# A change to a kernel

A Trainium2 kernel in raw Bass. Each change is traced through the code before it is run; then its result is given, and at the end why.

## The inputs

From the reference program:

~~~python
kernel_name = 'mk_conv_preact_d4_conv_nhwc256_r4_734199'
~~~

The reference program's inputs, by name, type and shape:

~~~text
x: float32 [8, 32, 32, 64]
L0_conv_wg: float32 [3, 3, 64]
L0_conv_wg1: float32 [3, 3, 64]
L0_conv_g_gamma: float32 [64]
L0_conv_g_beta: float32 [64]
L0_conv_g_mean: float32 [64]
L0_conv_g_var: float32 [64]
L0_conv_g1_gamma: float32 [64]
L0_conv_g1_beta: float32 [64]
L0_conv_g1_mean: float32 [64]
L0_conv_g1_var: float32 [64]
L0_conv_out_gamma: float32 [64]
L0_conv_out_beta: float32 [64]
L0_conv_out_mean: float32 [64]
L0_conv_out_var: float32 [64]
L1_conv_kernel: float32 [3, 3, 64, 64]
L1_conv_bias: float32 [64]
L2_conv_ln_g: float32 [64]
L2_conv_ln_b: float32 [64]
L2_conv_in_proj_w: float32 [256, 64]
L2_conv_conv_w: float32 [128, 4]
L2_conv_conv_b: float32 [128]
L2_conv_x_proj_w: float32 [36, 128]
L2_conv_dt_proj_w: float32 [128, 4]
L2_conv_dt_proj_b: float32 [128]
L2_conv_A_log: float32 [128, 16]
L2_conv_D: float32 [128]
L2_conv_out_proj_w: float32 [64, 128]
L2_conv_proj_w: float32 [64, 64]
L2_conv_proj_b: float32 [64]
L2_conv_skip_scale: float32 [1]
~~~

## The kernel

This version passes the check below. Parts that the changes do not touch are left out, as marked.

~~~python
import concourse.bass as bass
from concourse import mybir
from contextlib import ExitStack
fp32 = mybir.dt.float32
bf16 = mybir.dt.bfloat16
ALU = mybir.AluOpType
ACT = mybir.ActivationFunctionType
AX = mybir.AxisListType
B, H, W, C = 8, 32, 32, 64
PAIRS = B // 2
HALVES = PAIRS // 2
L = H * W
P = 128
# ... lines 14 to 16 left out
D_STATE = 16
STEPS = 5
OFF_PE = 3
PE_TAPS = [9 * w + tap for w in range(2) for tap in range(OFF_PE, 9)]
FRAME = (H + 2) * (W + 2)
GN_EPS, BN_EPS, LN_EPS = 1e-5, 1e-3, 1e-5
DT = 0.2
# ... lines 24 to 33 left out
def fused_blocks(nc, x, vec, mats, conv_w, in_w, xbc_w, xdt_w, dtp_w, out_w, proj_w, out):
    ctx = ExitStack()
    with ctx:
        def sb(name, cols, dt=fp32, parts=P):
            return ctx.enter_context(nc.sbuf_tensor(name, [parts, cols], dt))
        sems = {}
        def S(name):
            if name not in sems:
                sems[name] = ctx.enter_context(nc.semaphore("s_" + name))
            return sems[name]
        xres = [sb(f"xres{k}", L) for k in range(2)]
        vecs = sb("vecs", NVEC + 32)
        mat = sb("mat", len(MAT) * P)
        convw = sb("convw", 9 * P)
        inw = sb("inw", 8 * C)
        xbcw = sb("xbcw", 96)
        xbc2 = sb("xbc2", P)
        dtw = sb("dtw", P)
        xdtw = sb("xdtw", P, parts=4)
        dtpw = sb("dtpw", P, parts=4)
        outw = sb("outw", C)
        projw = sb("projw", P)
        skipI = sb("skipI", P)
        diagD = sb("diagD", P)
# ... lines 58 to 63 stand in the diff
        sel = ctx.enter_context(nc.sbuf_tensor("sel", [96, BANK], bf16))
        def mt(name):
            return mat[:, M[name] * P:(M[name] + 1) * P]
        def vc(name):
            return vecs[:, V[name]:V[name] + 1]
        ident = mt("ident")
        PS = [ctx.enter_context(nc.psum_tensor(f"ps{i}", [P, 2 * BANK], fp32)) for i in range(4)]
        ROWS34 = (H + 2) * W
        stage0 = [("fz", FRAME), ("fr", FRAME), ("hw", H * (W + 2)), ("X", ROWS34), ("Y", ROWS34)]
        stage0 += [(n, L) for n in ["XY", "sden", "R", "Dc", "Kx", "Ky", "g", "g1", "G", "G1", "Pmx", "Pmy", "P0", "Pe", "Sc"]]
        later = [("cfz", FRAME), ("XNC", L), ("SZ", 2 * L), ("DL", 2 * L), ("DU", 2 * L), ("XS", 2 * L), ("BCS", L), ("BT", L // 2)]
        later += [(n, L) for n in ["W0", "W1", "W2", "W3", "W4", "W5", "R1", "X2"]]
        arena_cols = max(sum(n for _, n in stage0), sum(n for _, n in later))
        A, D = [], []
        for k in range(2):
# ... lines 79 to 90 left out
            d["TB"] = d["BCS"][:, 0:L // 2] if k else d["BCS"][:, L // 2:L]
            at = sum(n for _, n in later[:6])
            d["DA2"] = arena[:, at + L // 2:at + L // 2 + L]
# ... lines 94 to 98 left out
        F = [{"X2": D[k]["X2"]} for k in range(2)]
        for name, at in [("SQ", ("DL", 1)), ("XN", ("DU", 0)), ("V1", ("DU", 1)), ("X3", ("XS", 0)),
                         ("T1", ("XS", 1)), ("A2", ("DL", 0)), ("T2", ("DL", 1)), ("OT", None)]:
            F[0][name] = D[0][at[0]][:, at[1] * L:at[1] * L + L] if at else D[0]["R1"]
# ... lines 103 to 109 stand in the diff
        ROWS = sb("ROWS", L)[:, :]
        TB = [ROWS, D[1]["R1"]]
# ... lines 112 to 119 left out
        rows = nc.dram_tensor("c_rows", [2, 2 * D_STATE, L], fp32, kind="Internal").ap()
        block = ctx.enter_context(nc.Block())
        def img(t):
            return t[:, 0:L].rearrange("p (h w) -> p h w", h=H)
# ... lines 124 to 175 left out
        def den_ps(h, k):
            return PS[0] if h > 0 and k == 0 else PS[2 * k + 1]
# ... lines 178 to 196 left out
        def plain(eng):
            eng.sem_inc(S("waited"), 1)
# ... lines 199 to 201 left out
        def load_x(eng, h, k):
            for b in range(2):
                dst = xres[k][:, :].rearrange("p (k b c) -> p b k c", b=2, c=C)[:, b]
                eng.dma_start(dst, x_pix[4 * h + 2 * k + b]).then_inc(S("next_x" if h else f"loaded{k}"), 16)
        out_v = out.rearrange("b l (kb kq) c -> b kq l kb c", kq=4)
        def store_quarter(eng, h, k, kq):
            src = F[k]["OT"][32 * kq:32 * kq + 32, :].rearrange("l (kb b c) -> l kb b c", b=2, c=C)
            for b in range(2):
                eng.dma_start(out_v[4 * h + 2 * k + b][kq], src[:, :, b]).then_inc(S(f"stored{k}"), 16)
        @block.sync
        def _(sp):
            for name in PRIMED:
                sp.sem_inc(S(name), 1)
            sp.dma_start(vecs[:, :], vec).then_inc(S("vecs"), 16)
            sp.dma_start(mat[:, :], mats).then_inc(S("mats"), 16)
            for dst, src in [(convw[:, :], conv_w), (inw[:, :], in_w), (xbcw[:, :], xbc_w), (xdtw[:, :], xdt_w), (dtpw[:, :], dtp_w),
                             (outw[:, :], out_w), (projw[:, :], proj_w)]:
                sp.dma_start(dst, src).then_inc(S("weights"), 16)
            def store_rows(h, k):
                sp.wait_ge(S("kept_c"), 2 * h + k + 1)
                sp.dma_start(rows[k], rows_of(k)[32:64, :]).then_inc(S(f"rows{k}"), 16)
            def c_row(h, s):
                j = s // D_STATE
                if s % (2 * D_STATE) == 0:
                    sp.wait_ge(S(f"rows{j // 2}"), 16 * h + 16)
                if s >= 4:
                    sp.wait_ge(S("hc"), SCANS * h + s - 3)
                row = rows[j // 2, D_STATE * (j % 2) + s % D_STATE, :]
                sp.dma_start(CB[s % 4][:, :], row.partition_broadcast(P)).then_inc(S(f"c{s % 4}"), 16)
            def roll_by_dma(dst, src, up):
# ... lines 232 to 250 stand in the diff
                c_row(h, 1)
                sp.wait_ge(S("xs1"), 2 * h + 2)
                plain(sp)
# ... lines 254 to 256 left out
                if h + 1 < HALVES:
                    for k in range(2):
                        sp.wait_ge(S("X2"), 2 * h + k + 1)
                        plain(sp)
                        load_x(sp, h + 1, k)
                for s in range(4, SCANS):
# ... lines 263 to 269 stand in the diff
        @block.gpsimd
        def _(pool):
# ... lines 272 to 274 left out
            pool.wait_ge(S("setup"), 3)
            tt(par[:, 6:9], par[:, 6:9], cpow[:, 0:3], ALU.pow).then_inc(S("bn_rstd"), 1)
# ... lines 277 to 282 left out
            def relu_part(h, j):
                pool.wait_ge(S("sp"), 4 * h + j + 1)
# ... lines 285 to 296 left out
            def source(h, k):
                a = A[k]
                pool.wait_ge(S("a_P0"), 2 * h + k + 1)
                pool.wait_ge(S("a_Pm"), 2 * h + k + 1)
                tt(img(a["Sc"]), img(a["Sc"]), frm(a["fz"])[:, 1:33, 1:33], ALU.mult).then_inc(S("a_Sc"), 1)
# ... lines 302 to 308 stand in the diff
                load_x(pool, 0, k)
            for k in range(2):
# ... lines 311 to 314 left out
            tt(plus, top, bottom, ALU.add).then_inc(S("bn_rstd"), 1)
# ... lines 316 to 321 left out
            tt(plus, plus, middle_row, ALU.add).then_inc(S("bn_rstd"), 1)
            for h in range(HALVES):
# ... lines 324 to 329 left out
                with pool.Fori(0, STEPS) as t:
                    for k in range(2):
# ... lines 332 to 337 stand in the diff
                        pool.wait_ge(S(f"a{k}_x"), 2 * it + 1)
                        tt(a["G1"][:, :], a["R"], a["XY"], ALU.add).then_inc(S(f"a{k}_x"), 1)
# ... lines 340 to 366 left out
        def _(pe):
# ... lines 368 to 372 left out
            pe.wait_ge(S("setup"), 3 + len(PE_TAPS) + 1)
# ... lines 374 to 377 left out
            def group_mean(t, h, g, k):
                pe.wait_ge(S(f"group{k}"), g_stats(h, g))
                mm(g_ps(h, g, k)[:, 0:2], mt("group_mean"), t["ag"][:, 0:2], start=True, stop=True).then_inc(S(f"gmean{k}"), 1)
            def project(ps, w, src):
                for n in range(2):
                    last = mm(half(ps, n)[0:w.shape[1], :], w, half(src, n), start=True, stop=True)
                return last
# ... lines 385 to 405 left out
            def divergence(h, k):
# ... lines 407 to 412 left out
                g, ps = img(a["g"]), img(PS[2 * k])
                for n in range(2):
                    r = slice(HB * n, HB * n + HB)
                    mm(ps[:, r, :], mt("roll_diff"), img(a["g1"])[:, r, :], start=True, stop=False)
                    mm(ps[:, r, 0:31], ident, g[:, r, 1:32], start=False, stop=False)
                    mm(ps[:, r, 31:32], ident, g[:, r, 0:1], start=False, stop=False)
# ... lines 419 to 436 stand in the diff
                    pe.wait_ge(S("bn_rstd"), 7)
                pe.wait_ge(S("c_v"), 8 * h + 4 * k + i + 1)
# ... lines 439 to 464 left out
            def dt_proj(h, k, b):
                i = 2 * h + b
                pe.wait_ge(S(f"xs{k}"), i + 1)
                project(x_ps(k, b), dtw[:, :], D[k]["XS"][:, b * L:b * L + L]).then_inc(S(f"dt{k}"), 1)
            def bc_proj(h, k):
                pe.wait_ge(S("par"), 2)
# ... lines 471 to 511 left out
            def sum_of(h, s):
                j, first = s // D_STATE, s % D_STATE == 0
# ... lines 514 to 540 left out
            def xn2_channels(h, k):
                pe.wait_ge(S("xn2"), 2 * h + k + 1)
                transposes(F[k]["XN"], final_ps(h, k)).then_inc(S("xn2T"), 1)
            def last_proj(h, k):
                pe.wait_ge(S("v1"), 2 * h + k + 1)
                project(PS[2], projw[:, :], F[k]["V1"]).then_inc(S("proj"), 1)
            def x3_pixels(h, k):
# ... lines 548 to 550 left out
                transposes(F[k]["X3"], pixel_ps(h, k)).then_inc(S("n3T"), 1)
# ... lines 552 to 556 left out
            def a2_pixels(h, k):
                pe.wait_ge(S("a2"), 2 * h + k + 1)
                transposes(F[k]["A2"], pixel_ps(h, k)).then_inc(S("a2T"), 1)
# ... lines 560 to 580 left out
            for h in range(HALVES):
                if h == 0:
# ... lines 583 to 585 left out
                    depthwise(h, 1, 0, 0)
                    depthwise(h, 1, 0, 1)
# ... lines 588 to 594 stand in the diff
                    depthwise(h, 0, 1, 1)
                    xn2_channels(h - 1, 1)
# ... lines 597 to 604 left out
                    depthwise(h, 1, 1, 1)
                    a2_pixels(h - 1, 1)
# ... lines 607 to 613 stand in the diff
                        it = STEPS * h + t
                        mix = PS[2 * k]
# ... lines 616 to 620 left out
                        for name, count, mname, src in [("c", 2 * it + 1, "roll_up", "Pmy"), ("c", 2 * it + 2, "roll_down", "sden"),
                                                        ("e", it + 1, "ident", "X")]:
                            pe.wait_ge(S(f"a{k}_{name}"), count)
                            for n in range(2):
                                last = mm(half(mix, n), mt(mname), half(a[src], n), start=False, stop=(name == "e"), skip_group_check=True)
# ... lines 626 to 788 left out
            for n in range(2):
                pe.wait_ge(S("v1"), 2 * HALVES + n)
                mm(half(PS[2], n), projw[:, :], half(F[1]["V1"], n), start=True, stop=True).then_inc(S("proj"), 1)
# ... lines 792 to 801 left out
            for n, name, count in [(0, "t2", 2 * HALVES), (1, "end_t2", 1)]:
                pe.wait_ge(S(name), count)
                mm(half(PS[3], n), mt("dct"), half(F[1]["T2"], n), start=False, stop=True, skip_group_check=True)\
                    .then_inc(S("final"), 1)
        @block.scalar
        def _(act):
            def av(out_, in_, func, scale=1.0, bias=0.0, accum_out=None):
                return nc.scalar.activation(out_, in_, func, bias=bias, scale=scale, accum_out=accum_out)
# ... lines 810 to 812 left out
            act.wait_ge(S("dtw"), 1)
            av(dtw[:, :], PS[3][:, 0:P], ACT.Identity).then_inc(S("dtw"), 1)
# ... lines 815 to 821 stand in the diff
                    act.wait_ge(S("mo"), 2 * h - 1 + k)
                fr = frm(a["fr"])
                gnorm(a, fr[:, 1:33, 1:33], img(xres[k]), h, 0, k).then_inc(S(f"a{k}_fri"), 1)
                act.wait_ge(S(f"a{k}_fri"), 4 * h + 1)
                av(fr[:, 1:33, 0:1], fr[:, 1:33, 2:3], ACT.Identity).then_inc(S(f"a{k}_fri"), 1)
                av(fr[:, 1:33, 33:34], fr[:, 1:33, 31:32], ACT.Identity).then_inc(S(f"a{k}_fri"), 1)
                act.wait_ge(S(f"a{k}_fri"), 4 * h + 3)
                av(fr[:, 0:1, :], fr[:, 2:3, :], ACT.Identity)
                av(fr[:, 33:34, :], fr[:, 31:32, :], ACT.Identity).then_inc(S(f"a{k}_fri"), 1)
                gnorm(a, wrapped(a["hw"])[:, :, 1:33], img(xres[k]), h, 0, k).then_inc(S(f"a{k}_h"), 1)
            def first_tap(h, k, w):
# ... lines 833 to 839 left out
                        act.wait_ge(S("a0_gg1"), 2 * h + 2)
                else:
# ... lines 842 to 859 stand in the diff
                t = A[k]["g1" if w == 0 else "g"]
                c = 2 - 2 * w
                act.wait_ge(S(f"a_conv{w}"), 2 * h + k + 1)
                av(t, conv_ps(h, k, w)[:, :], ACT.Relu, par[:, c:c + 1], par[:, c + 1:c + 2]).then_inc(S(f"a{k}_gg1"), 1)
            def from_D(h, k):
                a = A[k]
                act.wait_ge(S("a_D"), 2 * h + k + 1)
                if h > 0 and k == 0:
                    act.wait_ge(S("stored0"), 128 * h)
                ins = av(a["P0"], a["Dc"], ACT.Identity, 2.0, -1.0)
                if k == 1:
                    ins.then_inc(S("a_P0"), 1)
                else:
                    av(a["Sc"], a["Dc"], ACT.Identity, 2 * DT).then_inc(S("a_P0"), 1)
# ... lines 874 to 878 left out
            def field(k):
                hc = wrapped(A[k]["hw"])[:, :, 1:33]
                av(img(PS[2 * k + 1]), hc, ACT.Identity).then_inc(S(f"a{k}_act"), 1)
            def seed(h, k):
                if k == 0:
                    act.wait_ge(S("a_Sc"), h + 1)
                else:
                    act.wait_ge(S("a_Sc1"), h + 1)
                av(PS[2 * k][:, :], A[k]["Sc"], ACT.Identity).then_inc(S(f"a{k}_act"), 1)
# ... lines 888 to 892 left out
            def square(h, k, g):
                act.wait_ge(S(["n2T", "mo"][g]), 2 * h + k + 1)
                av([D, F][g][k]["SQ"], (PS[2] if g == 1 else PS[2 * k])[:, :], ACT.Square).then_inc(S("csq"), 1)
            def layer_scale(h, k):
                act.wait_ge(S("xnT"), 2 * h + k + 1)
                av(D[k]["XNC"], PS[2 * k + 1][:, :], ACT.Identity, vc("ln_g"), vc("ln_b")).then_inc(S("xnc"), 1)
            def silu_x(h, k, b):
                i = 2 * h + b
                act.wait_ge(S(f"cconv{k}"), 4 * i + 4)
                av(D[k]["XS"][:, b * L:b * L + L], D[k]["XI"], ACT.Silu, 1.0, vc("m_conv_b")).then_inc(S(f"xs{k}"), 1)
            def abs_x(h, k, b):
                d, i, cols = D[k], 2 * h + b, slice(b * L, b * L + L)
# ... lines 905 to 909 left out
            def ln_of(h, j):
                act.wait_ge(S("sp"), 4 * h + j + 1)
                av(UU[j], UU[j], ACT.Ln).then_inc(S("ln"), 1)
            def silu_z(h, k, b):
                act.wait_ge(S(f"z{k}"), 2 * h + b + 1)
                av(D[k]["SZ"][:, b * L:b * L + L], z_ps(k, b)[:, :], ACT.Silu).then_inc(S(f"sz{k}"), 1)
# ... lines 916 to 963 left out
            def copy_x3(h, k):
                act.wait_ge(S("n3T"), 2 * h + k + 1)
                av(F[k]["T1"], pixel_ps(h, k)[:, :], ACT.Identity).then_inc(S("t1"), 1)
# ... lines 967 to 972 left out
            def copy_a2(h, k):
                act.wait_ge(S("a2T"), 2 * h + k + 1)
                av(F[k]["T2"], pixel_ps(h, k)[:, :], ACT.Identity).then_inc(S("t2"), 1)
            def copy_out(h, k):
                act.wait_ge(S("final"), 2 * h + k + 1)
                cols = slice(0, BANK if last_tail(h, k) else L)
                av(F[k]["OT"][:, cols], final_ps(h, k)[:, cols], ACT.Identity).then_inc(S("ot"), 1)
# ... lines 980 to 982 left out
            def small_variance(h, k):
                v = D[k]["v"]
                act.wait_ge(S(f"lstep{k}"), 2 * h + 2)
                av(v[:, :], v[:, :], ACT.Identity, 1.0 / C, par[:, 12:13]).then_inc(S("lvar"), 1)
            def keep_x_sums(h, k):
# ... lines 988 to 993 left out
                act.sem_inc(S(f"group{k}"), 1)
            def x3_sums(h, k):
                ag = D[k]["ag"]
                act.wait_ge(S("X3"), 2 * h + k + 1)
                av(F[k]["A2"], F[k]["X3"], ACT.Square, accum_out=ag[:, 1:2]).then_inc(S(f"gstep{k}"), 1)
                act.wait_ge(S(f"gstep{k}"), 5 * g_count(h, 3) - 4)
                av(F[k]["A2"], F[k]["X3"], ACT.Identity, accum_out=ag[:, 0:1]).then_inc(S(f"group{k}"), 1)
            def small_group_var(t, h, g, k):
                ag, step, n0 = t["ag"], S(f"gstep{k}"), 5 * g_count(h, g) - 4
                act.wait_ge(S(f"gmean{k}"), g_count(h, g))
                av(ag[:, 2:3], g_ps(h, g, k)[:, 0:1], ACT.Identity, -1.0 / L).then_inc(step, 1)
                av(ag[:, 3:4], g_ps(h, g, k)[:, 1:2], ACT.Identity, 1.0 / L, par[:, 11:12]).then_inc(step, 1)
                act.wait_ge(step, n0 + 2)
                av(ag[:, 4:5], ag[:, 2:3], ACT.Square).then_inc(step, 2)
                act.wait_ge(step, n0 + 4)
                av(t["gn"][:, 0:1], ag[:, 4:5], ACT.Identity, -1.0, ag[:, 3:4]).then_inc(S(f"group{k}"), 1)
            def small_group_shift(t, h, g, k):
                act.wait_ge(S(f"grstd{k}"), g_count(h, g))
                if g == 3:
                    av(t["gn"][:, 1:2], t["ag"][:, 2:3], ACT.Identity, par[:, 13:14]).then_inc(S("root_h"), 1)
# ... lines 1014 to 1017 left out
            def zero_framed(h, k):
                a = A[k]
                act.wait_ge(S("a_x"), 2 * h + k + 1)
                gnorm(a, frm(a["fz"])[:, 1:33, 1:33], img(xres[k]), h, 0, k).then_inc(S("a_fz"), 1)
            def last_scale(h, k):
                act.wait_ge(S("xn2T"), 2 * h + k + 1)
                av(F[k]["V1"], final_ps(h, k)[:, :], ACT.Identity, vc("ln_g"), vc("ln_b")).then_inc(S("v1"), 1)
# ... lines 1025 to 1031 left out
            first_tap(0, 1, 0)
            first_tap(0, 1, 1)
# ... lines 1034 to 1041 stand in the diff
                    relu(h, 1, 0)
                    from_D(h, 0)
                    reciprocal(h, 1)
                else:
# ... lines 1046 to 1059 left out
                    squares(h, 1)
# ... lines 1061 to 1068 left out
                if h == 0:
                    relu(h, 1, 1)
                    from_D(h, 1)
# ... lines 1072 to 1097 stand in the diff
                        field(k)
                        seed(h, k)
                for k in range(2):
                    a = A[k]
                    act.wait_ge(S(f"a{k}_h"), (STEPS + 1) * h + STEPS + 1)
                    av(img(PS[2 * k + 1]), wrapped(a["hw"])[:, :, 1:33], ACT.Relu, par[:, 4:5], par[:, 5:6]).then_inc(S("a_bnout"), 1)
                    if k == 1:
                        middle_product(h, 0)
                    gnorm(D[k], frm(D[k]["cfz"])[:, 1:33, 1:33], img(xres[k]), h, 1, k).then_inc(S("c_fz"), 1)
# ... lines 1107 to 1197 left out
            for n in range(2):
                act.wait_ge(S("mo"), 2 * HALVES + n)
                av(half(F[1]["SQ"], n), half(PS[2], n), ACT.Square).then_inc(S("csq"), 1)
            for n in range(2):
                act.wait_ge(S("xn2T"), 2 * HALVES + n)
                av(half(F[1]["V1"], n), half(PS[3], n), ACT.Identity, vc("ln_g"), vc("ln_b")).then_inc(S("v1"), 1)
            for n in range(2):
                act.wait_ge(S("n3T"), 2 * HALVES + n)
                av(half(F[1]["T1"], n), half(PS[0], n), ACT.Identity).then_inc(S("t1"), 1)
# ... lines 1207 to 1209 left out
            av(a2[:, :, 1:H], ps[:, :, 1:H], ACT.Identity, D[1]["gn"][:, 0:1])
            av(a2[:, :, 0:1], ps[:, :, 0:1], ACT.Identity, D[1]["gn"][:, 0:1], D[1]["gn"][:, 1:2]).then_inc(S("a2"), 1)
# ... lines 1212 to 1217 stand in the diff
                store_quarter(act, h, 1, kq)
        @block.vector
        def _(dve):
            tt = nc.vector.tensor_tensor
            stt = nc.vector.scalar_tensor_tensor
# ... lines 1223 to 1234 left out
            for n, name in enumerate(["g", "g1", "out"]):
                ts(par[:, 6 + n:7 + n], vc(name + "_var"), BN_EPS, None, ALU.add).then_inc(S("setup"), 1)
            dve.wait_ge(S("mats"), 16)
            for t in PE_TAPS:
                ts(blk(diag, t), ident, vecs[:, V_WG + t:V_WG + t + 1], None, ALU.mult).then_inc(S("setup"), 1)
            link(tt(centering[:, :], ident, centering[:, :], ALU.add))
            ts(skipI[:, :], centering[:, :], vc("skip"), None, ALU.mult)
            ts(diagD[:, :], ident, vc("m_D"), None, ALU.mult)
            nc.vector.tensor_copy(sel[:, :].rearrange("k (j m) -> k j m", m=16),
                                  vecs[0:96, NVEC:NVEC + 32].unsqueeze(2).to_broadcast([96, 32, 16])).then_inc(S("setup"), 1)
            for k in range(2):
                dve.memset(A[k]["fz"], 0.0).then_inc(S("setup"), 1)
# ... lines 1247 to 1252 stand in the diff
            for b in range(2):
                part = xbc2[:, b * 64:b * 64 + 64].rearrange("k (q m) -> k q m", m=32)
                mine, other = slice(D_STATE * b, D_STATE * b + D_STATE), slice(D_STATE * (1 - b), D_STATE * (1 - b) + D_STATE)
                dve.memset(part[:, :, other], 0.0)
                last = nc.vector.tensor_copy(part[:, :, mine], xbcw[:, 0:2 * D_STATE].rearrange("k (q m) -> k q m", m=D_STATE))
            last.then_inc(S("par"), 1)
            link(nc.vector.reduce_sum(par[:, 14:15], outw[:, :], axis=AX.X))
            link(ts(par[:, 14:15], par[:, 14:15], 1.0 / C, None, ALU.mult))
            ts(outw[:, :], outw[:, :], par[:, 14:15], None, ALU.subtract).then_inc(S("par"), 1)
            dve.wait_ge(S("bn_rstd"), 2)
            for n, (name, f) in enumerate([("g", DT), ("g1", DT), ("out", 1.0)]):
                link(stt(par[:, 9:10], vc(name + "_gamma"), f, par[:, 6 + n:7 + n], ALU.mult, ALU.mult))
                link(tt(par[:, 10:11], vc(name + "_mean"), par[:, 9:10], ALU.mult))
                ts(par[:, 2 * n:2 * n + 1], par[:, 9:10], 1.0, None, ALU.mult).then_inc(S("par"), 1)
                stt(par[:, 2 * n + 1:2 * n + 2], vc(name + "_beta"), f, par[:, 10:11], ALU.mult, ALU.subtract).then_inc(S("par"), 1)
                dve.wait_ge(S("par"), 2 * n + 4)
            def stats(src, t, h, g, k):
                step, n0 = S(f"gstep{k}"), 5 * g_count(h, g) - 5
                nc.vector.bn_stats(t["st"][:, 0:6], half(src, 0)).then_inc(step, 1)
                nc.vector.bn_stats(t["st"][:, 6:12], half(src, 1)).then_inc(step, 1)
                dve.wait_ge(step, n0 + 2)
                nc.vector.bn_aggr(t["ag"][:, 0:2], t["st"][:, :]).then_inc(step, 1)
                dve.wait_ge(step, n0 + 3)
                stt(t["ag"][:, 1:2], t["ag"][:, 0:1], t["ag"][:, 0:1], t["ag"][:, 1:2], ALU.mult, ALU.add).then_inc(S(f"group{k}"), 1)
            def group_var(t, h, g, k):
                step, n0 = S(f"gstep{k}"), 5 * g_count(h, g) - 2
                dve.wait_ge(S(f"gmean{k}"), g_count(h, g))
                ts(t["ag"][:, 2:4], g_ps(h, g, k)[:, 0:2], 1.0, None, ALU.mult).then_inc(step, 1)
                dve.wait_ge(step, n0 + 1)
                stt(t["ag"][:, 4:5], t["ag"][:, 2:3], t["ag"][:, 2:3], t["ag"][:, 3:4], ALU.mult, ALU.subtract).then_inc(step, 1)
                dve.wait_ge(step, n0 + 2)
                ts(t["gn"][:, 0:1], t["ag"][:, 4:5], -1.0, GN_EPS, ALU.mult, ALU.add).then_inc(S(f"group{k}"), 1)
            def group_shift(t, h, g, k):
                dve.wait_ge(S(f"grstd{k}"), g_count(h, g))
                stt(t["gn"][:, 1:2], t["ag"][:, 2:3], -(H ** 0.5) if g == 3 else -1.0, t["gn"][:, 0:1], ALU.mult, ALU.mult).then_inc(S(f"group{k}"), 1)
# ... lines 1288 to 1297 left out
            def variance(k, h, g):
                d, step = D[k], S(f"lstep{k}")
                dve.wait_ge(S("csq"), 4 * h + 2 * g + k + 1)
                nc.vector.reduce_sum(d["v"][:, :], v3([D, F][g][k]["SQ"]), axis=AX.X).then_inc(step, 1)
                if g == 0:
                    dve.wait_ge(step, 2 * h + 1)
                    ts(d["v"][:, :], d["v"][:, :], 1.0 / C, LN_EPS, ALU.mult, ALU.add).then_inc(S("lvar"), 1)
            def normalize(k, h, g):
                d, t = D[k], [D, F][g][k]
                dve.wait_ge(S("lrstd"), 4 * h + 2 * g + k + 1)
                tt(v3(t["XN"]), v3(PS[2] if g == 1 else PS[2 * k]), d["r"][:, :].unsqueeze(2).to_broadcast([P, 16, C]), ALU.mult).then_inc(S(["xn", "xn2"][g]), 1)
            def sobel_views(k):
                a = A[k]
                X = a["X"].rearrange("p (h w) -> p h w", w=W)
                Y = a["Y"].rearrange("p (h w) -> p h w", w=W)
                return a, frm(a["fr"]), X, Y, S(f"a{k}_sob")
            def sobel_sums(h, k):
                a, fr, X, Y, sob = sobel_views(k)
                dve.wait_ge(S(f"a{k}_fri"), 4 * h + 4)
                tt(X, fr[:, :, 0:32], fr[:, :, 2:34], ALU.add).then_inc(sob, 1)
                tt(Y, fr[:, :, 2:34], fr[:, :, 0:32], ALU.subtract).then_inc(sob, 1)
                dve.wait_ge(sob, 4 * h + 1)
                stt(X, fr[:, :, 1:33], 2.0, X, ALU.mult, ALU.add).then_inc(sob, 1)
            def sobel_differences(h, k):
                a, fr, X, Y, sob = sobel_views(k)
                dve.wait_ge(sob, 4 * h + 3)
                tt(img(a["XY"]), Y[:, 0:32, :], Y[:, 2:34, :], ALU.add).then_inc(sob, 1)
                tt(img(a["R"]), X[:, 2:34, :], X[:, 0:32, :], ALU.subtract)
                dve.wait_ge(sob, 4 * h + 4)
                stt(img(a["XY"]), Y[:, 1:33, :], 2.0, img(a["XY"]), ALU.mult, ALU.add).then_inc(S("a_sobel"), 1)
# ... lines 1328 to 1330 left out
            def taps(h, k, w):
                t = img(conv_ps(h, k, w))
                dve.wait_ge(S("a_tap0"), 4 * h + 2 * k + w + 1)
                for tap in range(1, off_pe(h, k, w)):
                    if tap > 1:
                        dve.wait_ge(S("a_tap"), taps_done(h, k, w) + tap - 1)
                    col, dy, dx = V_WG + 9 * (1 - w) + tap, tap // 3, tap % 3
# ... lines 1338 to 1361 stand in the diff
                fractions_K(h, k)
            def times_D(h, k, w):
                a = A[k]
                if w == 0:
                    dve.wait_ge(S("a_D"), 2 * h + k + 1)
# ... lines 1367 to 1370 left out
                tt(a[out_][:, :], a[in_][:, :], a["Dc"][:, :], ALU.mult).then_inc(S(f"a{k}_G"), 1)
            def last_source(h):
                a = A[1]
                dve.wait_ge(S("a_D"), 2 * h + 2)
                stt(img(a["Sc"]), img(a["Dc"]), 2 * DT, frm(a["fz"])[:, 1:33, 1:33], ALU.mult, ALU.mult).then_inc(S("a_Sc1"), 1)
            def y_neighbours(h, k):
# ... lines 1377 to 1380 left out
                dve.wait_ge(S(f"a{k}_G"), 2 * h + 1)
                tt(a["Pmy"], a["Ky"], a["G1"], ALU.subtract).then_inc(S("a_Py"), 1)
                tt(a["R"], a["Ky"], a["G1"], ALU.add).then_inc(S("a_Py"), 1)
            def x_neighbours(h, k):
                a = A[k]
                dve.wait_ge(S(f"a{k}_G"), 2 * h + 2)
                tt(a["Pmx"], a["Kx"], a["G"], ALU.subtract)
                tt(a["G"], a["Kx"], a["G"], ALU.add).then_inc(S("a_Pm"), 1)
            def minus_E(h, k):
                a = A[k]
                dve.wait_ge(S("a_div"), 2 * h + k + 1)
# ... lines 1392 to 1405 stand in the diff
            def previous(h, k, t):
                a, it = A[k], STEPS * h + t
                dve.wait_ge(S(f"mix{k}"), ONE + 2 * it + 1)
                tt(img(a["g"]), img(a["P0"]), img(PS[2 * k + 1]), ALU.mult).then_inc(S(f"a{k}_g"), 1)
            def new_h(h, k, t):
# ... lines 1411 to 1413 left out
                tt(wrapped(a["hw"])[:, :, 1:33], img(PS[2 * k]), img(a["G1"]), ALU.add).then_inc(S(f"a{k}_h"), 1)
# ... lines 1415 to 1419 left out
            def add_stage0(h, k):
                dve.wait_ge(S("a_bnout"), 2 * h + k + 1)
                tt(xres[k][:, :], xres[k][:, :], PS[2 * k + 1][:, :], ALU.add).then_inc(S("mid_step"), 1)
                dve.wait_ge(S("mid_step"), middle(h, f"add{k}"))
                stats(xres[k], D[k], h, 1, k)
            def wino_input(h, k, i):
                rows, j = by_rows(frm(D[k]["cfz"])), WINO[i]
                r = [rows[:, 0:16, 0], rows[:, 0:16, 1], rows[:, 1:17, 0], rows[:, 1:17, 1]]
                first, second, op = [(0, 2, ALU.subtract), (1, 2, ALU.add), (2, 1, ALU.subtract), (1, 3, ALU.subtract)][j]
                if i == 0:
                    dve.wait_ge(S("c_fz"), 2 * h + k + 1)
                tt(D[k]["CV"][:, j], r[first], r[second], op).then_inc(S("c_v"), 1)
# ... lines 1432 to 1497 left out
            def scan_step(h, s):
# ... lines 1499 to 1504 left out
                nc.vector.tensor_tensor_scan(HS[s % 3], DA[s % 3], PS[q][:, :], 0.0, ALU.mult, ALU.add).then_inc(S("scan"), 1)
# ... lines 1506 to 1508 left out
            def add_block(h, k):
                dve.wait_ge(S("proj"), 2 * h + k + 1)
                stt(F[k]["X3"].rearrange("p (w h) -> p h w", w=W), img(PS[2]), vc("proj_b"), img(D[k]["X2"]), ALU.add, ALU.add).then_inc(S("X3"), 1)
# ... lines 1512 to 1517 left out
            for h in range(HALVES):
# ... lines 1519 to 1534 left out
                else:
# ... lines 1536 to 1556 left out
                    minus_E(h, 0)
# ... lines 1558 to 1560 left out
                    products(h, 0, 0)
                    last_source(h)
                    minus_E(h, 1)
# ... lines 1564 to 1578 stand in the diff
                    step(h, t)
                    previous(h, 0, t + 1)
                    products(h, 1, t + 1)
                step(h, STEPS - 2)
                products(h, 1, STEPS - 1)
# ... lines 1584 to 1665 left out
            for n in range(2):
                v = groups(d["v"], n)
                dve.wait_ge(S("csq"), 4 * HALVES + n)
                nc.vector.reduce_sum(v, half(f["SQ"], n).rearrange("p (g c) -> p g c", c=C), axis=AX.X).then_inc(S("lvar"), 1)
                dve.wait_ge(S("lvar"), 4 * HALVES + 2 * n)
                ts(v, v, 1.0 / C, LN_EPS, ALU.mult, ALU.add).then_inc(S("lvar"), 1)
# ... lines 1672 to 1676 left out
            for n in range(2):
                r = slice(HB * n, HB * n + HB)
                dve.wait_ge(S("proj"), 2 * HALVES + n)
                stt(f["X3"].rearrange("p (w h) -> p h w", w=W)[:, r], img(PS[2])[:, r], vc("proj_b"), img(d["X2"])[:, r], ALU.add, ALU.add)\
# ... lines 1681 to 1687 left out
            ts(a2[:, :, 1:H], ps[:, :, 1:H], d["gn"][:, 0:1], None, ALU.mult)
            ts(a2[:, :, 0:1], ps[:, :, 0:1], d["gn"][:, 0:1], d["gn"][:, 1:2], ALU.mult, ALU.add).then_inc(S("a2"), 1)
# ... lines 1690 to 1695 stand in the diff
    import concourse.bacc as bacc
    from concourse.bass_utils import run_bass_kernel_spmd
# ... lines 1698 to 1726 left out
    up = np.zeros((P, P), np.float32)
    up[prev, r] = 1.0
# ... lines 1729 to 1758 left out
~~~

## The check

Each version is built for the chip and then run in the instruction-level simulator with its race detector on. The run must end, and the outputs must be finite and agree with the reference within bounds. A version can fail by a data race, a semaphore race, a deadlock, NaN or inf, wrong values, a read of memory that it has not written, or a refusal by the build. The simulator fills memory that was never written with NaN and refuses most reads of bytes that still belong to an earlier tile. The race detector takes semaphore waits and drains, with what follows from them, as order. Queue order serves between TensorE's matmuls and transposes, except in the row-tile case below; on another engine it does not order a compute instruction's write after an earlier compute instruction's read, whatever the distance. It also counts as data races, when nothing orders them, two engines on one PSUM bank and 32-partition quadrant, reads included; two matmuls from different row tiles of one tiling mode into one bank and quadrant; and two Pool instructions in which different Q7 cores both read or both write the same 16 partitions, the cores being counted from each operand's start partition. A wait on an engine's compute instruction covers its earlier compute instructions. Most reads of SBUF or PSUM bytes last written under another tensor's name are refused, padding included.

## Change 1, to the kernel above

~~~diff
--- before.py
+++ after.py
@@ -58,6 +58,7 @@
         Amat = sb("Amat", D_STATE)
         par = sb("par", 16)
         cpow = sb("cpow", 16)
+        ycol = sb("ycol", 1)
         centering = sb("centering", P)
         diag = sb("diag", 18 * P)
         WINO_W = [convw[:, 0:3 * P], diag[:, 0:3 * P], diag[:, 9 * P:12 * P], convw[:, 6 * P:9 * P]]
@@ -103,7 +104,7 @@
         for name, at in [("SQ", "W3"), ("XN", "R1"), ("V1", "W2"), ("X3", "W4"), ("T1", "W3"), ("A2", "W2"),
                          ("T2", "R1")]:
             F[1][name] = D[1][at]
-        F[1]["OT"] = A[1]["sden"]
+        F[1]["OT"] = A[1]["fr"][:, 0:L]
         UU = [D[0]["W4"], D[0]["W5"], D[1]["W4"], D[1]["W5"]]
         DA = [D[0]["W0"], D[0]["W1"], D[1]["DA2"]]
         HS = [D[0]["W4"], D[0]["W5"], sb("HS2", L)[:, :]]
@@ -232,19 +233,23 @@
                 for g in (0, C):
                     here, there = (g + 1, g) if up else (g, g + 1)
                     sp.dma_start(dst[here:here + C - 1, :], src[there:there + C - 1, :]).then_inc(S("rolled"), 16)
-                    edge, other = (g, g + C - 1) if up else (g + C - 1, g)
-                    sp.dma_start(dst[edge:edge + 1, :], src[other:other + 1, :]).then_inc(S("rolled"), 16)
-            def roll_first_pair(h):
-                a = A[0]
-                sp.wait_ge(S("a_Py"), 4 * h + 2)
-                sp.wait_ge(S("a_Pm"), 2 * h + 1)
-                roll_by_dma(a["Kx"], a["Pmy"], up=False)
+                edge, other = (0, C - 1) if up else (C - 1, 0)
+                sp.dma_start(dst[edge:edge + C + 1:C, :], src[other:other + C + 1:C, :]).then_inc(S("rolled"), 16)
+            def roll_pair(h, k):
+                a, n = A[k], 2 * h + k
+                if n > 0:
+                    sp.wait_ge(S("rolled"), 96 * n)
+                sp.wait_ge(S("a_Py"), 2 * n + 1)
+                roll_by_dma(a["Y"][:, 0:L], a["Pmy"], up=False)
+                sp.wait_ge(S("a_Py"), 2 * n + 2)
                 roll_by_dma(a["Ky"], a["R"], up=True)
             def store_out(h, k):
                 sp.wait_ge(S("ot"), 2 * h + k + (2 if last_tail(h, k) else 1))
                 plain(sp)
                 for kq in range(2 if last_tail(h, k) else 4):
                     store_quarter(sp, h, k, kq)
+            for k in range(2):
+                roll_pair(0, k)
             for h in range(HALVES):
                 store_rows(h, 0)
                 c_row(h, 0)
@@ -263,7 +268,8 @@
                     c_row(h, s)
                 store_out(h, 0)
                 if h + 1 < HALVES:
-                    roll_first_pair(h + 1)
+                    for k in range(2):
+                        roll_pair(h + 1, k)
                 store_out(h, 1)
             for k in range(2):
                 sp.wait_ge(S(f"stored{k}"), 128 * HALVES)
@@ -302,7 +308,7 @@
             def previous_product(h, k):
                 a = A[k]
                 pool.wait_ge(S("a_P0"), 2 * h + k + 1)
-                pool.wait_ge(S("a_Pm"), 2 * h + k + 1)
+                pool.wait_ge(S(f"a{k}_G"), 2 * h + 2)
                 pool.wait_ge(S("a_div"), 2 * h + k + 1)
                 tt(img(a["g"]), img(a["P0"]), frm(a["fz"])[:, 1:33, 1:33], ALU.mult).then_inc(S(f"a{k}_g"), 1)
             for k in range(2):
@@ -332,6 +338,7 @@
                         a, it = A[k], STEPS * h + t
                         hw = wrapped(a["hw"])
                         pool.wait_ge(S("a_Q6"), 2 * h + k + 1)
+                        pool.wait_ge(S("a_Pm"), 2 * h + k + 1)
                         pool.wait_ge(S(f"a{k}_act"), 3 * it + 1)
                         tt(img(a["R"]), img(a["Pmx"]), hw[:, :, 0:32], ALU.mult)
                         tt(img(a["XY"]), img(a["G"]), hw[:, :, 2:34], ALU.mult).then_inc(S(f"a{k}_x"), 1)
@@ -419,18 +426,6 @@
                     mm(ps[:, r, 1:32], mt("neg_ident"), g[:, r, 0:31], start=False, stop=False)
                     last = mm(ps[:, r, 0:1], mt("neg_ident"), g[:, r, 31:32], start=False, stop=True)
                 last.then_inc(S("a_div"), 1)
-            def roll_down(h, k):
-                pe.wait_ge(S("a_Py"), 4 * h + 2 * k + 1)
-                if h > 0 and k == 0:
-                    pe.wait_ge(S("a1_gg1"), 2 * h + 2)
-                project(PS[2 * k + 1], mt("roll_down"), A[k]["Pmy"]).then_inc(S("a_rollm"), 1)
-            def roll_up(h, k):
-                pe.wait_ge(S("a_Py"), 4 * h + 2 * k + 2)
-                pe.wait_ge(S("a_Pe"), 2 * h + k + 1)
-                project(PS[2 * k], mt("roll_up"), A[k]["R"]).then_inc(S("a_rollp"), 1)
-            def rolls(h, k):
-                roll_down(h, k)
-                roll_up(h, k)
             def wino_product(h, k, i):
                 j = WINO[i]
                 if j in (1, 2):
@@ -588,7 +583,6 @@
                     divergence(h, 0)
                     depthwise(h, 1, 1, 0)
                     depthwise(h, 1, 1, 1)
-                    rolls(h, 0)
                 else:
                     depthwise(h, 0, 0, 1)
                     depthwise(h, 0, 1, 0)
@@ -607,7 +601,6 @@
                     keep_x3(h - 1, 1)
                     second_dct(h - 1, 1)
                 divergence(h, 1)
-                rolls(h, 1)
                 with pe.Fori(0, STEPS) as t:
                     for k in range(2):
                         a = A[k]
@@ -815,7 +808,7 @@
             act.wait_ge(S("vecs"), 16)
             av(Amat[:, :], vecs[:, V_ALOG:V_ALOG + D_STATE], ACT.Exp).then_inc(S("dtw"), 1)
             act.wait_ge(S("par"), 8)
-            act.wait_ge(S("setup"), 3 + len(PE_TAPS) + 6)
+            act.wait_ge(S("setup"), 3 + len(PE_TAPS) + 8)
             def frames(h, k):
                 a = A[k]
                 if h > 0:
@@ -842,18 +835,23 @@
                     act.wait_ge(S("a_open"), 2 * k + 1 + w)
                 col = V_WG + 9 * (1 - w)
                 av(img(conv_ps(h, k, w)), frm(A[k]["fz"])[:, 0:H, 0:W], ACT.Identity, vecs[:, col:col + 1]).then_inc(S("a_tap0"), 1)
-            def squares(h, k):
+            def squares(h, k, full=True):
                 a = A[k]
                 act.wait_ge(S("a_sobel"), 2 * h + k + 1)
                 av(a["Dc"][:, 0:L], a["R"][:, 0:L], ACT.Square, 0.5).then_inc(S(f"a{k}_sq"), 1)
                 av(a["Kx"][:, 0:L], a["XY"][:, 0:L], ACT.Square, 0.5).then_inc(S(f"a{k}_sq"), 1)
                 act.wait_ge(S(f"a{k}_sq"), 2 * h + 2)
                 av(a["X"][:, 0:L], a["Dc"][:, 0:L], ACT.Identity, 1.0, 1.0)
+                av(a["Ky"], a["Kx"][:, 0:L], ACT.Identity, 1.0, ycol[:, :]).then_inc(S("a_XYone"), 1)
+                if full:
+                    one_plus_square(h, k)
+            def one_plus_square(h, k):
+                a = A[k]
                 av(a["Y"][:, 0:L], a["Kx"][:, 0:L], ACT.Identity, 1.0, 1.0).then_inc(S("a_XYone"), 1)
             def reciprocal(h, k):
                 a = A[k]
-                act.wait_ge(S("a_den"), 4 * h + 2 * k + 2)
-                av(a["R"], den_ps(h, k)[:, :], ACT.Ln).then_inc(S("a_rec"), 1)
+                act.wait_ge(S("a_den"), 2 * h + k + 1)
+                av(a["R"], den_ps(h, k)[:, :], ACT.Ln, 1.0, par[:, 15:16]).then_inc(S("a_rec"), 1)
                 act.wait_ge(S("a_rec"), 4 * h + 2 * k + 1)
                 av(a["R"], a["R"], ACT.Exp, -1.0).then_inc(S("a_rec"), 1)
             def relu(h, k, w):
@@ -1034,8 +1032,9 @@
             for h in range(HALVES):
                 if h == 0:
                     frames(h, 1)
+                    squares(h, 0, full=False)
                     relu(h, 0, 0)
-                    squares(h, 0)
+                    one_plus_square(h, 0)
                     reciprocal(h, 0)
                     relu(h, 0, 1)
                     squares(h, 1)
@@ -1072,26 +1071,14 @@
                     for k in range(2):
                         wrap(h, k, 0)
                 for k in range(2):
-                    a = A[k]
+                    act.wait_ge(S("rolled"), 96 * (2 * h + k + 1))
+                    act.sem_inc(S("a_Q6"), 1)
+                    act.wait_ge(S("a1_gg1"), 2 * h + 2)
+                    field(k)
+                    act.wait_ge(S("a_Pe"), 2 * h + k + 1)
+                    seed(h, k)
                     if h > 0 and k == 0:
-                        act.wait_ge(S("rolled"), 128)
-                        act.sem_inc(S("a_Q5"), 1)
-                        act.sem_inc(S("a_Q6"), 1)
-                        act.wait_ge(S("a1_gg1"), 2 * h + 2)
-                        field(0)
-                        act.wait_ge(S("a_Pe"), 2 * h + 1)
-                        seed(h, 0)
                         from_D(h, 1)
-                        continue
-                    act.wait_ge(S("a_rollm"), h + k + 1)
-                    act.wait_ge(S("a_Pm"), 2 * h + k + 1)
-                    av(a["Kx"][:, :], PS[2 * k + 1][:, :], ACT.Identity).then_inc(S("a_Q5"), 1)
-                    act.wait_ge(S("a_rollp"), h + k + 1)
-                    av(a["Ky"][:, :], PS[2 * k][:, :], ACT.Identity).then_inc(S("a_Q6"), 1)
-                    act.wait_ge(S("a_Q5"), 2 * h + k + 1)
-                    field(k)
-                    act.wait_ge(S("a_Q6"), 2 * h + k + 1)
-                    seed(h, k)
                 with act.Fori(1, STEPS) as t:
                     for k in range(2):
                         wrap(h, k, t)
@@ -1212,6 +1199,7 @@
             act.wait_ge(S("a2T"), 2 * HALVES)
             av(half(F[1]["T2"], 0), half(PS[0], 0), ACT.Identity).then_inc(S("t2"), 1)
             act.wait_ge(S("final"), 2 * HALVES)
+            act.wait_ge(S("stored1"), 128 * (HALVES - 1))
             av(half(F[1]["OT"], 0), half(PS[3], 0), ACT.Identity).then_inc(S("ot"), 1)
             act.wait_ge(S("ot"), 2 * h + 3)
             for kq in (2, 3):
@@ -1247,6 +1235,8 @@
             dve.memset(par[:, 11:12], GN_EPS).then_inc(S("setup"), 1)
             dve.memset(par[:, 12:13], LN_EPS).then_inc(S("setup"), 1)
             dve.memset(par[:, 13:14], H ** 0.5).then_inc(S("setup"), 1)
+            dve.memset(par[:, 15:16], -4 * DT * DT).then_inc(S("setup"), 1)
+            dve.memset(ycol[:, :], 1.0 + 2 * DT).then_inc(S("setup"), 1)
             dve.wait_ge(S("dtw"), 3)
             link(ts(Amat[:, :], Amat[:, :], -1.0, None, ALU.mult))
             dve.wait_ge(S("weights"), 16 * 7)
@@ -1338,24 +1328,24 @@
                     stt(t, frm(A[k]["fz"])[:, dy:dy + H, dx:dx + W], vecs[:, col:col + 1], t, ALU.mult, ALU.add).then_inc(S("a_tap"), 1)
             def denominator(h, k):
                 a, den = A[k], den_ps(h, k)[:, :]
-                dve.wait_ge(S("a_XYone"), 2 * h + k + 1)
+                dve.wait_ge(S("a_XYone"), 4 * h + 2 * k + 1)
                 dve.wait_ge(S(f"a{k}_gg1"), 2 * h + 1)
-                tt(a["XY"][:, 0:L], a["X"][:, 0:L], a["Y"][:, 0:L], ALU.mult).then_inc(S("a_XY"), 1)
-                tt(den, a["X"][:, 0:L], a["Y"][:, 0:L], ALU.add).then_inc(S("a_den"), 1)
-                dve.wait_ge(S("a_XY"), 2 * h + k + 1)
-                dve.wait_ge(S("a_den"), 4 * h + 2 * k + 1)
-                stt(den, den, 2 * DT, a["XY"], ALU.mult, ALU.add).then_inc(S("a_den"), 1)
+                stt(den, a["X"][:, 0:L], 2 * DT, a["Ky"], ALU.add, ALU.mult).then_inc(S("a_den"), 1)
             def fractions_D(h, k):
                 a, newton, den = A[k], S("a_newton"), den_ps(h, k)[:, :]
+                n0 = 6 * h + 3 * k
                 dve.wait_ge(S("a_rec"), 4 * h + 2 * k + 2)
-                tt(den, den, a["R"], ALU.mult).then_inc(newton, 1)
-                dve.wait_ge(newton, 4 * h + 2 * k + 1)
+                dve.wait_ge(S("a_den"), 2 * h + k + 1)
+                stt(den, den, -4 * DT * DT, a["R"], ALU.add, ALU.mult).then_inc(newton, 1)
+                dve.wait_ge(newton, n0 + 1)
                 stt(den, den, -2.0, a["R"], ALU.add, ALU.mult).then_inc(newton, 1)
-                dve.wait_ge(newton, 4 * h + 2 * k + 2)
-                stt(a["Dc"], den, -1.0, a["XY"], ALU.mult, ALU.mult).then_inc(S("a_D"), 1)
+                dve.wait_ge(newton, n0 + 2)
+                dve.wait_ge(S("a_XYone"), 4 * h + 2 * k + 2)
+                stt(a["Kx"], den, -2 * DT, a["Y"][:, 0:L], ALU.mult, ALU.mult).then_inc(newton, 1)
+                dve.wait_ge(newton, n0 + 3)
+                stt(a["Dc"], a["Kx"], 0.5 / DT, a["X"][:, 0:L], ALU.mult, ALU.mult).then_inc(S("a_D"), 1)
             def fractions_K(h, k):
                 a, den = A[k], den_ps(h, k)[:, :]
-                stt(a["Kx"], den, -2 * DT, a["Y"][:, 0:L], ALU.mult, ALU.mult)
                 stt(a["Ky"], den, -2 * DT, a["X"][:, 0:L], ALU.mult, ALU.mult).then_inc(S("a_K"), 1)
             def fractions(h, k):
                 fractions_D(h, k)
@@ -1392,14 +1382,12 @@
                 if h > 0 and k == 0:
                     dve.wait_ge(S("stored0"), 128 * h)
                 tt(a["Pe"], a["Dc"], PS[2 * k][:, :], ALU.mult).then_inc(S("a_Pe"), 1)
-            def products(h, k, t, first=False):
+            def products(h, k, t):
                 a, it = A[k], STEPS * h + t
                 field = img(PS[2 * k + 1])
                 dve.wait_ge(S(f"a{k}_act"), 3 * it + 2)
                 dve.wait_ge(S(f"mix{k}"), ONE + 2 * it)
-                if first and h > 0 and k == 1:
-                    dve.wait_ge(S("stored1"), 128 * h)
-                tt(img(a["Pmy"]), img(a["Kx"]), field, ALU.mult).then_inc(S(f"a{k}_c"), 1)
+                tt(img(a["Pmy"]), img(a["Y"]), field, ALU.mult).then_inc(S(f"a{k}_c"), 1)
                 tt(img(a["sden"]), img(a["Ky"]), field, ALU.mult).then_inc(S(f"a{k}_c"), 1)
                 dve.wait_ge(S("a_Pe"), 2 * h + k + 1)
                 tt(img(a["X"]), img(a["Pe"]), field, ALU.mult).then_inc(S(f"a{k}_e"), 1)
@@ -1564,15 +1552,15 @@
                     times_D(h, 1, 1)
                     x_neighbours(h, 1)
                     previous(h, 0, 0)
-                    products(h, 1, 0, first=True)
+                    products(h, 1, 0)
                 if h == 0:
                     times_D(h, 1, 0)
                     y_neighbours(h, 1)
                     times_D(h, 1, 1)
                     x_neighbours(h, 1)
+                    products(h, 0, 0)
+                    minus_E(h, 1)
                     last_source(h)
-                    minus_E(h, 1)
-                    products(h, 0, 0)
                     previous(h, 0, 0)
                     products(h, 1, 0)
                 with dve.Fori(0, STEPS - 2) as t:
@@ -1690,6 +1678,7 @@
             dve.wait_ge(S("a2T"), 2 * HALVES + 1)
             nc.vector.tensor_copy(half(f["T2"], 1), half(PS[0], 1)).then_inc(S("end_t2"), 1)
             dve.wait_ge(S("final"), 2 * HALVES + 1)
+            dve.wait_ge(S("stored1"), 128 * (HALVES - 1))
             nc.vector.tensor_copy(half(f["OT"], 1), half(PS[3], 1)).then_inc(S("ot"), 1)
 def kernel(**inputs):
     import numpy as np
~~~

### Trace

1. Hunks in order.
- `ycol` [128,1] is added.
- `F[1]["OT"]` moves from `A[1]["sden"]` to `A[1]["fr"][:, 0:L]`.
- SP gets `roll_pair` for every pair, three DMAs per roll on `rolled`, writing `Y[:, 0:L]` and `Ky`. It is called for h=0 and h=1.
- Pool: `previous_product` waits `a{k}_G` instead of `a_Pm`, and the loop gains an `a_Pm` wait.
- PE: the rolls are dropped.
- ACT: the setup count is +8, `squares` is split, `Ky` becomes a temporary, Ln gets a bias, and field/seed come after `rolled`. The end gains a `stored1` wait.
- DVE: two memsets, a one-step denominator, three newton increments, `products` on `Y` with its `stored1` wait removed, h=0 reordered, and an end `stored1` wait.

2. Setup count. Three variance columns, 12 `PE_TAPS`, one `sel`, two `fz` and memsets 11 to 13 gave 3+12+6. Columns 15 and `ycol` make 3+12+8, so ACT reads `ycol` and `par[:, 15:16]` written. `par` has 16 columns, so 15 is legal.

3. Roll arithmetic. Up: the body DMA puts rows 0..62 into 1..63, and 64..126 into 65..127. The edge slice `0:65:64` gives rows 0,64, and `63:128:64` gives 63,127. Down mirrors this. Partition stepping sits in dim 0, which is where a DMA takes its partitions. Each roll is 3 DMAs, so a pair gives 6×16 = 96. Pair n waits `96*n` first: 0, 96, 192, 288. ACT waits `96*(2h+k+1)`: 96, 192, 288, 384. No later pair's increments can meet an earlier wait.

4. Do the roll destinations have earlier readers? `Y` is last read in `fractions_D`, before `y_neighbours` signals `a_Py`. The up-roll waits `2n+2`, after both `tt` that read `Ky`. Sources `Pmy` and `R` are next written after `a{k}_act` counts or `a_Q6`, which ACT raises only after `rolled`. Closed.

5. Denominator values. `X` is s+1 and `Ky` is r+1.4, so (X+0.4)·Ky = XY+0.4(X+Y)+0.16 with Y=r+1. The Ln bias and the first Newton line each subtract 0.16. `Kx = -0.4·den·Y`, and `Dc` multiplies by 2.5·X, giving the old -den·X·Y. Newton counts are `6h+3k`: 0, 3, 6, 9. `a_XYone` is odd after the `Ky` line and even after the `Y` line; the split order for (0,0) still gives 1, then 2. `a_den` is one per pair, and the waits match. `Ky` is overwritten in `fractions_K` only after the `a_den` wait. Values agree.

6. Deadlock at h=0? `products(0,0,0)` now precedes `minus_E(0,1)`. It needs `seed(0,0)`, hence `rolled` 96, `a1_gg1` 2, `a_Pe` 1 and `a_Sc` 1. None of these needs `minus_E(0,1)`. `seed(0,1)` then follows `last_source`. On SP, `roll_pair(0,1)` needs `a_Py` 4, from `y_neighbours(0,1)`, ahead of `products(0,0,0)`. No cycle appears. At h=1 `store_out(0,1)` stands behind `roll_pair(1,1)`, whose `a_Py` 8 no longer depends on a store of pair 1.

7. PSUM after the roll removal. `field(k)` writes `PS[2k+1]` after `rolled`, which follows the DVE reads of the denominator. `seed` writes `PS[2k]` after `a_Pe`, the DVE read of the divergence. Bank order holds for these.

8. What bytes is the new OT? `stage0` opens with `fz` 1156 and `fr` 1156; `later` opens with `cfz` 1156, then `XNC` 1024. The slicing lines are left out, but `at = sum(n for _, n in later[:6])` with `arena[:, at + ...]` places `later` from column 0 in list order. The waits on `stored0` before `P0` and `Pe` fit the same for `stage0`: `R1` is 18052..19076, `P0` 17864..18888, `Pe` from 18888. So `fr[:, 0:L]` is columns 1156..2180, and `D[1]["XNC"]` is 1156..2180: the same bytes.

9. Is OT of (0,1) written after `fr` of (1,1) is read? `squares(h, 1)` on ACT waits `a_sobel`, after the DVE sobel reads. The `copy_out(0,1)` call is in left-out lines, so its place cannot be read; if after `squares`, it is ordered.

10. Who writes columns 1156..2180 of arena 1 after the store of (0,1) starts reading? SP issues `store_out(0,1)` with eight DMAs on `stored1`, reaching 128. In half 1, `layer_scale(1,1)` on ACT runs `av(D[k]["XNC"], PS[2 * k + 1][:, :], ...)` after only `act.wait_ge(S("xnT"), 2 * h + k + 1)`. Does that chain contain `stored1` ≥ 128? The old chain did: `products(h, 1, 0, first=True)` waited `stored1` on DVE, and all of half 1's later work followed it. That wait is deleted.

11. The remaining printed `stored1` waits are SP's final one and the two new ones, directly before the last OT writes. Both are after `final` of (1,1), long after `layer_scale(1,1)`. SP does not wait on the store between halves; issuing it proves nothing about completion. Later DMAs from SP (`store_rows(1,0)`, `c_row`) do not help: the Trainium skill says completion is not FIFO per issuing engine, and nothing ahead of `layer_scale(1,1)` waits for them. `rolled` 384 belongs to DMAs issued before the store, so it says nothing of it.

12. Could left-out lines hold such a wait? That is not visible. An earlier ACT wait on `stored1` would make the new ACT wait at the end idle, which points the other way. The time between is long, five steps of the loop, so values would probably be right; the access is still unordered.

13. Weighing. Counts, roll slices, algebra and queue order agree. The fault met first is a data race: the DMA store of pair 1's half-0 output reads arena-1 columns 1156..2180 while half 1's `XNC` write has no ordering after it, since the `stored1` wait left `products` and reappeared only before the final OT write. The forecast is that the race detector reports it, with some doubt from the omitted lines.

Verdict before the run: it fails with a data race (chance of passing: 32 in 100).

### Result

The version failed with a data race.

~~~text
RaceCondition: Single-core race (core 0)
WRITE(arena1) without proper synchronization with prior op READ(arena1) that updates s_stored1 to 16, but this WRITE only waited on s_stored1 >= 0. The prior op is SDMA packets on HWDGE queue of SP (qSPDynamicHW) engines 0,1,2,3,4,5,6,7,8,9,10,11,12,13,14,15 (#111 on engine 0).
Prior Instruction I-251 :  SP DMACopy out=[dt.float32@out_set+131072:[[256, 256], [1, 1], [1, 64]]] in=[dt.float32@arena1_set+1156:[[20936, 32], [128, 8], [1, 64]]] queue=qSPDynamicHW mode=Copy oob_is_err=True cce_op=AluOpType.bypass single_packet=False ant_dge_precooked=False  update:S[s_stored1]+=16
Current Instruction I-5597 : ACT Activation wait:S[s_xnT]>=4 out=[dt.float32@arena1_set+1156:[[20936, 128], [1, 1024]]] in=[dt.float32@ps3_set:[[1024, 128], [1, 1024]], dt.float32@vecs_set+14:[[90, 128], [1, 1]], dt.float32@vecs_set+13:[[90, 128], [1, 1]], 0] func=ActivationFunctionType.Identity  update:S[s_xnc]++1
~~~

## Trying a fix

Step 10 found this. ACT's write I-5597, which waits `xnT` >= 4, is `layer_scale(1, 1)`; its `stored1` count is 0 against SP's store I-251, both at arena1+1156. The repair must supply all eight stores, 128, before that write.

~~~diff
--- before.py
+++ after.py
@@ -894,4 +894,6 @@
             def layer_scale(h, k):
                 act.wait_ge(S("xnT"), 2 * h + k + 1)
+                if h > 0 and k == 1:
+                    act.wait_ge(S("stored1"), 128 * h)
                 av(D[k]["XNC"], PS[2 * k + 1][:, :], ACT.Identity, vc("ln_g"), vc("ln_b")).then_inc(S("xnc"), 1)
             def silu_x(h, k, b):
~~~

Eight DMAs of 16 give 128, so the `XNC` write follows every read of the old `OT`. SP issues them after `roll_pair(1, 1)`, which needs nothing from this write, so no cycle appears. The next `stored1` increments follow the last `ot`, after this wait. The detector had passed half 1's field stage before stopping here; a fault hidden in the later left-out stages or a wrong value remains possible, but looks unlikely. Chance of passing: 88 in 100.

The patched version passed the check.

The run confirms that with `stored1` >= 128 before the half-1 `XNC` write of pair 1, the detector finds no race and the outputs agree in the simulator; the patched version was not run on a chip. The patch cures the fault. It gives up the overlap of that write with the store. The two late `stored1` waits stay; the one on ACT is now redundant by program order.

## Why change 1 failed

The rule comes from the message and from the Trainium skill's page "DMA: Bandwidth & Descriptors": only the full increment, not a part of it, shows that a DMA has finished, so a wait for that count, here 8×16 = 128, orders an engine's write to its source after the DMA.

Before the change `OT` was `sden`, and `products(h, 1, 0, first=True)` waited for that count before rewriting it.

A chip has nothing ordering the pair either, so output could be corrupted; the long gap makes that unlikely, and it was not run.

The trace in hindsight. The forecast was right. Steps 8, 10 and 11 decided it, giving the reader, the writer, the columns and the missing wait.

One detail of step 6 is false. `products(0,0,0)` waits `a0_act` >= 2. `field` and `seed` add one each and the counts go up by three a turn, so the unprinted `wrap` likely adds the first and `field(0)` reaches 2; `seed(0,0)` and its `a_Sc` are then not needed. The finding of no cycle stands: dropping a need adds no cycle, and the patched version ran to its end. The words "no longer" in step 6 are also wrong: DVE's old `stored1` wait stood in `products(1, 1, 0)`, behind `y_neighbours(1, 1)`, so it never held back `a_Py` 8.

Recounted: 5576 + 15×1024 = 20936, the arena stride in the message; `R1` 18052..19076; `P0` 17864..18888; 96 per `rolled` pair; newton starts 0, 3, 6, 9.

Step 8 inferred the arena order from left-out slicing lines, and the message bears it out for `OT` and `XNC`. Step 9 left the place of `copy_out(0,1)` open; the report does not settle it, though the pass of the patched version shows no race there in the simulator. Step 12's doubt about a hidden `stored1` wait is settled by the `>= 0`: none was ordered before this write. The trace named no second fault, and the patched version met none.

To carry over. When a DMA-stored buffer is moved to another part of a reused arena, find the first later write to the new bytes under any name, and check that a wait on the store's full count is ordered before that write, on its own engine or through what it waits for; such a wait only before the next use of the buffer's own name is too late.
